# A change to a kernel

A Trainium2 kernel in Tile for eight cores. Each change is traced through the code before it is run; then its result is given, and at the end why.

## The kernel

This version passes the check below. Parts that the changes do not touch are left out, as marked.

~~~python
import numpy as np
import ml_dtypes
from concourse import mybir
import concourse.bass as bass
F32 = mybir.dt.float32
BF = mybir.dt.bfloat16
I16 = mybir.dt.int16
AF = mybir.ActivationFunctionType
OP = mybir.AluOpType
AX = mybir.AxisListType
GROUPS = [list(range(8))]
ALL8 = ("core_a", "core_b", "hbm")
NB, L, S, D, H, DI = 4, 112, 375, 256, 16, 768
ST = 3
SP = S // ST
QMAX = 32767.0
def input_shard_spec():
    return {
        "x": (ALL8, None, None),
        "ctx_1024": (ALL8, None, None),
        "L0_ffn_w_gate": (ALL8, None),
        "L0_ffn_w_up": (ALL8, None),
        "L0_ffn_w_down": (None, ALL8),
    }
# ... lines 25 to 44 left out
ZFOLD = ["PDP", "DPD", "PDP", "PDX"]
ORDER = """
# ... lines 47 to 64 left out
class Plan:
    def __init__(self):
        self.tasks = {}
    def add(self, name, eng, dur, fn, **_):
        assert name not in self.tasks
        self.tasks[name] = (eng if isinstance(eng, str) else next(iter(eng)), fn)
    def emit(self):
        done = set()
        for word in ORDER.split():
            name, _, e = word.partition(":")
            eng, fn = self.tasks[name]
            fn({"A": "ACT", "D": "DVE", "P": "POOL", "": eng}[e])
            done.add(name)
        assert done == set(self.tasks)
def kernel(tc, ins, outs):
# ... lines 80 to 85 left out
    w_loc = nc.dram_tensor("ffn_gu_loc", [128, 384], BF)
    w_all = nc.dram_tensor("ffn_gu_all", [8, 128, 384], BF)
    d_loc = nc.dram_tensor("ffn_d_loc", [96, 256], BF)
    d_all = nc.dram_tensor("ffn_d_all", [8, 96, 256], BF)
    from contextlib import ExitStack
    with ExitStack() as es:
        cp = es.enter_context(tc.tile_pool(name="cp", bufs=1))
        wk = es.enter_context(tc.tile_pool(name="wk", bufs=2))
        sm = es.enter_context(tc.tile_pool(name="sm", bufs=8))
        as_ = ExitStack()
        ap = as_.enter_context(tc.tile_pool(name="ap", bufs=1))
        aw = as_.enter_context(tc.tile_pool(name="aw", bufs=2))
        U32 = mybir.dt.uint32
        junk = ap.tile([128, 512], BF, name="junk")
        nc.vector.memset(junk[:].bitcast(U32), 0)
        wpad = ap.tile([128, 2, 2, H, 32], BF, name="wpad")
        nc.gpsimd.memset(wpad[:].rearrange("p a k h e -> p (a k h) e")[:, :, 16:32].bitcast(U32), 0)
        bqrow = ap.tile([1, H, 32], BF, name="bqrow")
        nc.vector.memset(bqrow[:], 1.0)
        vs = ap.tile([L, NB, H, 17], BF, name="vs")
        nc.gpsimd.memset(vs[:].rearrange("p b h d -> p (b h) d")[:, :, 16:17], 1.0)
        vcd = ap.tile([SP, NB, ST, 8, 3, 16], BF, name="vcd")
        nc.gpsimd.memset(vcd[:].rearrange("p b t a c d -> p (b t a) c d")[:, :, 1].bitcast(U32), 0)
        neghalf = cp.tile([128, 1], F32, name="neghalf")
        nc.gpsimd.memset(neghalf[:], -0.5)
        fw = ap.tile([128, 704], BF, name="fw")
        nc.gpsimd.memset(fw[:].bitcast(U32), 0)
        xs = cp.tile([L + 1, NB, D], BF, name="xs")
        nc.sync.dma_start(out=xs[:L], in_=g("x").rearrange("b p c -> p b c"))
        identb_t = cp.tile([128, 128], BF, name="identb")
        nc.scalar.dma_start(out=identb_t[:], in_=c1_d[:])
        identb = identb_t[:]
        def wload(eng, name):
            t = cp.tile([128, 2, D], BF, name="w_" + name)
            eng.dma_start(out=t[:], in_=g(name).rearrange("(k p) n -> p k n", p=128))
            return t
# ... lines 122 to 124 left out
        c2 = cp.tile([128, 4 * L + L + 2], BF, name="c2")
# ... lines 126 to 130 left out
        ctxs = ap.tile([SP, NB, ST, D], BF, name="ctxs")
        def ctx_load(b):
            nc.sync.dma_start(out=ctxs[:, b], in_=g("ctx_1024")[b].rearrange("(p t) c -> p t c", t=ST))
        ctx_load(0)
        wk_c = wload(nc.sync, "L0_xattn_Wk")
        brow = cp.tile([128, 2, D], BF, name="brow")
# ... lines 137 to 139 left out
        bcol16 = cp.tile([128, 2], BF, name="bcol16")
# ... lines 141 to 148 left out
        x1 = cp.tile([L + 1, NB, D], BF, name="x1")
# ... lines 150 to 153 left out
        identf_t = cp.tile([128, 128], F32, name="identf")
        nc.gpsimd.tensor_copy(identf_t[:], identb)
        identf = identf_t[:]
        bqp = cp.tile([128, 4], F32, name="bqp")
        bcol = cp.tile([128, 2], F32, name="bcol")
        xT = ap.tile([128, 2, NB * L], BF, name="xT")
        ctxT = ap.tile([128, 2, NB, ST, SP], BF, name="ctxT")
        qT = ap.tile([128, 4, NB * L], BF, name="qT")
        kT = ap.tile([128, 4, NB * L], BF, name="kT")
        kcT = ap.tile([128, 2, NB, ST, SP], BF, name="kcT")
        vc = ap.tile([SP, NB, ST, D], BF, name="vc")
        rzs = ap.tile([L, NB, H], F32, name="rzs")
        zc = ap.tile([SP, NB, ST, 2, 4, 2], F32, name="zc")
        x2 = cp.tile([L, NB, D], F32, name="x2")
        x2m = cp.tile([L, NB], F32, name="x2m")
        x2T = cp.tile([128, 2, NB * L], F32, name="x2T")
        wg = cp.tile([128, 4, 8, 96], BF, name="wg")
        wd = cp.tile([128, 6, D], BF, name="wd")
        ps1 = ExitStack()
        pmm = ps1.enter_context(tc.tile_pool(name="pmm", bufs=4, space=bass.MemoryType.PSUM))
        psc = ps1.enter_context(tc.tile_pool(name="psc", bufs=2, space=bass.MemoryType.PSUM))
        def mm_tile(shape, dt=F32):
            return pmm.tile(shape, dt, name="mm", tag="mm")
        def warm(n, src, pool_tile):
            for _ in range(n):
                nc.tensor.matmul(pool_tile[:, :512], src[:, 0:128], src[:, 0:512], start=True, stop=True)
        ones_c = cp.tile([1, 1], BF, name="ones_c")
        nc.vector.memset(ones_c[:], 1.0)
        dummy = cp.tile([1, 1], F32, name="dummy")
        nc.scalar.activation(dummy[:], ones_c[:], AF.Exp)
        PLAN = Plan()
        add = PLAN.add
        P_ = {}
        W_ = {}
        def mm(tok, shape, dt=F32):
            P_[tok] = mm_tile(shape, dt)
            return P_[tok]
        def copy(e, dst, src_):
            if e == "ACT":
                nc.scalar.copy(dst, src_)
            else:
                nc.vector.tensor_copy(dst, src_)
        mmul = nc.tensor.matmul
        def t_warm(e):
            warm(5, junk, mm("warm", [128, 512]))
# ... lines 199 to 201 left out
        def f(e):
            p = mm("bqc", [128, 4])
            for m in range(4):
                mmul(p[:, m:m + 1], bqrow[:, m * 4:(m + 1) * 4].rearrange("p h e -> p (h e)"), ones_c[:], start=True, stop=True)
# ... lines 206 to 208 left out
            def f(e, k=k):
                tp = mm(f"xt{k}", [128, NB * L], BF)
                for b in range(NB):
                    nc.tensor.transpose(tp[:, b * L:(b + 1) * L], xs[:L, b, k * 128:(k + 1) * 128], identb[:L, :L])
# ... lines 213 to 215 left out
            add(f"wpad{i}", "DVE", 202, lambda e, i=i, w=w: nc.vector.tensor_copy(wpad[:, i, :, :, 0:16], w[:].rearrange("p k (h d) -> p k h d", h=H)), at=3700)
        add("bcol", "DVE", 70, lambda e: nc.vector.tensor_copy(bcol[:], bcol16[:]), at=6000)
        for m in range(4):
            for i, nm in enumerate("qk"):
                def f(e, m=m, i=i, nm=nm):
                    p = mm(f"p{nm}{m}", [128, NB, L])
                    for k in range(2):
                        mmul(p[:].rearrange("p b j -> p (b j)"), wpad[:, i, k].rearrange("p h e -> p (h e)")[:, m * 128:(m + 1) * 128], xT[:, k], start=k == 0, stop=k == 1)
                add(f"p{nm}{m}", "PE", 380, f, deps=["xT0", "xT1", f"wpad{i}"], alloc=("mm", f"p{nm}{m}"), at=5150)
            add(f"qT{m}", "ACT", 518, lambda e, m=m: nc.scalar.activation(qT[:, m], P_[f"pq{m}"][:].rearrange("p b j -> p (b j)"), AF.Identity, bias=bqp[:, m:m + 1], scale=1.0), deps=["bqp"], uses=[f"pq{m}"])
            add(f"kT{m}", "DVE", 535, lambda e, m=m: nc.vector.tensor_tensor(kT[:, m].rearrange("p (b j) -> p b j", b=NB), P_[f"pk{m}"][:], kb[:, m].unsqueeze(1).to_broadcast([128, NB, L]), OP.add), uses=[f"pk{m}"])
        def vsl(t, h):
            v = t.rearrange("p a c d -> p a (c d)")
            return v[:, h // 2, 16 * (h % 2):16 * (h % 2) + 32]
        sp16 = lambda a: a.rearrange("p (h d) -> p h d", h=H)
        sp4 = lambda a: a.rearrange("p (a c d) -> p a c d", a=8, c=2)
        def add_ln(pre, py_tok, b, dst, deps_dst):
            def f1(e):
                W_[pre + "st"] = sm.tile([L, 6], F32, name="st")
                nc.vector.bn_stats(W_[pre + "st"][:], P_[py_tok][:])
            def f2(e):
                W_[pre + "ag"] = sm.tile([L, 2], F32, name="ag")
                nc.vector.bn_aggr(W_[pre + "ag"][:], W_[pre + "st"][:])
            def f3(e):
                W_[pre + "ve"] = sm.tile([L, 1], F32, name="ve")
                nc.vector.tensor_scalar(W_[pre + "ve"][:], W_[pre + "ag"][:, 1:2], 1e-5, None, OP.add)
            def f4(e):
                W_[pre + "rs"] = sm.tile([L, 1], F32, name="rs")
                nc.gpsimd.tensor_tensor(W_[pre + "rs"][:], W_[pre + "ve"][:], neghalf[:L], OP.pow)
            def f5(e):
                nc.vector.tensor_scalar(dst, P_[py_tok][:], W_[pre + "ag"][:, 0:1], W_[pre + "rs"][:], OP.subtract, OP.mult)
# ... lines 247 to 253 left out
        for b in range(NB):
            bs = slice(b * L, (b + 1) * L)
            def f(e, b=b, bs=bs):
                pv = mm(f"pv{b}", [L, D])
                for k in range(2):
                    mmul(pv[:], xT[:, k, bs], wv_s[:, k], start=k == 0, stop=k == 1)
            add(f"pv{b}", "PE", 220, f, deps=["xT0", "xT1"], alloc=("mm", f"pv{b}"), at=6500)
            add(f"vs{b}", "DVE", 335, lambda e, b=b: nc.vector.tensor_tensor(vs[:, b, :, 0:16], sp16(P_[f"pv{b}"][:]), sp16(brow[:L, 0]), OP.add), uses=[f"pv{b}"], at=6500)
            for gp in range(2):
                def f(e, b=b, gp=gp, bs=bs):
                    sp = psc.tile([128, 2, 512], F32, name="sc", tag="sc")
                    P_[f"ss{b}{gp}"] = sp
                    for m in range(4):
                        for gg in range(2):
                            r = 32 * (gp * 2 + gg)
                            mmul(sp[:L, gg, m * L:(m + 1) * L], kT[r:r + 32, m, bs], qT[r:r + 32, m, bs], start=True, stop=True)
                def fe(e, b=b, gp=gp):
                    if b not in e_s:
                        e_s[b] = ap.tile([L, 4, 4, L], BF, name=f"e_s{b}")
                    nc.scalar.activation(e_s[b][:, gp * 2:gp * 2 + 2].rearrange("p g m q -> p g (m q)"), P_[f"ss{b}{gp}"][:L, :, :4 * L], AF.Exp, scale=0.25)
                add(f"ss{b}{gp}", "PE", 240, f, mode="r32", deps=[f"qT{m}" for m in range(4)] + [f"kT{m}" for m in range(4)], alloc=("sc", f"ss{b}{gp}"))
                add(f"se{b}{gp}", "ACT", 798, fe, uses=[f"ss{b}{gp}"])
            def f(e, b=b):
                uz = mm(f"uz{b}", [L, H, 17])
                for h in range(H):
                    mmul(uz[:, h], e_s[b][:, h % 4, h // 4], vs[:, b, h], start=True, stop=True)
            add(f"uz{b}", "PE", 1000, f, deps=[f"se{b}0", f"se{b}1", f"vs{b}"], alloc=("mm", f"uz{b}"))
            add(f"rs{b}", "DVE", 169, lambda e, b=b: nc.vector.reciprocal(rzs[:, b], P_[f"uz{b}"][:, :, 16]), uses=[f"uz{b}"])
            def f(e, b=b):
                W_[f"an{b}"] = aw.tile([L, H, 16], BF, name="an", bufs=4)
                nc.vector.tensor_tensor(W_[f"an{b}"][:], P_[f"uz{b}"][:, :, 0:16], rzs[:, b].unsqueeze(2).to_broadcast([L, H, 16]), OP.mult)
            add(f"an{b}", "DVE", 330, f, deps=[f"rs{b}"], uses=[f"uz{b}"])
            def f(e, b=b):
                tp = mm(f"at_{b}", [128, 2, L], BF)
                an = W_[f"an{b}"][:].rearrange("p h d -> p (h d)")
                for k in range(2):
                    nc.tensor.transpose(tp[:, k], an[:, k * 128:(k + 1) * 128], identb[:L, :L])
            add(f"at_{b}", "PE", 110, f, deps=[f"an{b}"], alloc=("mm", f"at_{b}"))
            def f(e, b=b):
                W_[f"at{b}"] = aw.tile([128, 2, L], BF, name="at", bufs=4)
                copy(e, W_[f"at{b}"][:], P_[f"at_{b}"][:])
            add(f"at{b}", {"DVE": 181, "ACT": 260}, 0, f, uses=[f"at_{b}"])
            def f(e, b=b):
                py = mm(f"py{b}", [L, D])
                for k in range(2):
                    mmul(py[:], W_[f"at{b}"][:, k], wo_s[:, k], start=k == 0, stop=False)
                mmul(py[:], ia[:L + 1], xs[:, b], start=False, stop=True)
            add(f"py{b}", "PE", 330, f, deps=[f"at{b}"], alloc=("mm", f"py{b}"))
            add_ln(f"s{b}", f"py{b}", b, x1[:L, b], [])
            def f(e, b=b):
                tp = mm(f"x1t{b}", [128, 2, L], BF)
                for k in range(2):
                    nc.tensor.transpose(tp[:, k], x1[:L, b, k * 128:(k + 1) * 128], identb[:L, :L])
            add(f"x1t{b}", "PE", 110, f, deps=[f"s{b}ln"], alloc=("mm", f"x1t{b}"))
            def f(e, b=b):
                W_[f"x1T{b}"] = aw.tile([128, 2, L], BF, name="x1T", bufs=4)
                copy(e, W_[f"x1T{b}"][:], P_[f"x1t{b}"][:])
            add(f"x1T{b}", {"DVE": 181, "ACT": 260}, 0, f, uses=[f"x1t{b}"])
            def f(e, b=b):
                pq = mm(f"pc{b}", [128, 2, L])
                for m in range(2):
                    for k in range(2):
                        mmul(pq[:, m], wq_c[:, k, m * 128:(m + 1) * 128], W_[f"x1T{b}"][:, k], start=k == 0, stop=k == 1)
            add(f"pc{b}", "PE", 200, f, deps=[f"x1T{b}"], alloc=("mm", f"pc{b}"))
            def f(e, b=b):
                q = ap.tile([128, 2, 2, L], BF, name=f"qc{b}")
                nc.vector.tensor_tensor(q[:], P_[f"pc{b}"][:].unsqueeze(2).to_broadcast([128, 2, 2, L]), mask.unsqueeze(1).unsqueeze(3).to_broadcast([128, 2, 2, L]), OP.mult)
                qc[b] = q
# ... lines 322 to 324 left out
                def f(e, b=b, k=k):
                    tp = mm(f"ct{b}{k}", [128, ST, 128], BF)
                    for t in range(ST):
                        nc.tensor.transpose(tp[:, t, :SP], ctxs[:, b, t, k * 128:(k + 1) * 128], identb[:SP, :SP])
# ... lines 329 to 331 left out
                def f(e, b=b, m=m):
                    pk = mm(f"ck{b}{m}", [128, ST * SP])
                    for k in range(2):
                        mmul(pk[:], wk_c[:, k, m * 128:(m + 1) * 128], ctxT[:, k, b].rearrange("p t s -> p (t s)"), start=k == 0, stop=k == 1)
                def fk(e, b=b, m=m):
                    dst, src_ = kcT[:, m, b].rearrange("p t s -> p (t s)"), P_[f"ck{b}{m}"][:]
                    if e == "ACT":
                        nc.scalar.activation(dst, src_, AF.Identity, bias=bcol[:, m:m + 1], scale=1.0)
                    else:
                        nc.vector.tensor_scalar(dst, src_, bcol[:, m:m + 1], None, OP.add)
# ... lines 342 to 344 left out
                def f(e, b=b, t=t):
                    pv = mm(f"cv{b}{t}", [SP, D])
                    for k in range(2):
                        mmul(pv[:], ctxT[:, k, b, t], wv_c[:, k], start=k == 0, stop=k == 1)
                add(f"cv{b}{t}", "PE", 220, f, deps=[f"cT{b}0", f"cT{b}1"], alloc=("mm", f"cv{b}{t}"))
                add(f"vc{b}{t}", "DVE", 335, lambda e, b=b, t=t: nc.vector.tensor_tensor(vc[:, b, t], P_[f"cv{b}{t}"][:], brow[:SP, 1], OP.add), uses=[f"cv{b}{t}"])
            for t in range(ST):
                for gp in range(2):
                    def f(e, b=b, t=t, gp=gp):
                        sp = psc.tile([128, 2, 512], F32, name="sc", tag="sc")
                        P_[f"cs{b}{t}{gp}"] = sp
                        for m in range(2):
                            for gg in range(2):
                                r = 32 * (gp * 2 + gg)
                                mmul(sp[:SP, gg, m * 2 * L:(m + 1) * 2 * L], kcT[r:r + 32, m, b, t], qc[b][r:r + 32, m].rearrange("p a l -> p (a l)"), start=True, stop=True)
                    def fe(e, b=b, t=t, gp=gp):
                        if b not in e_c:
                            e_c[b] = ap.tile([SP, ST, 4, 2, 2, L], BF, name=f"e_c{b}")
                        nc.scalar.activation(e_c[b][:, t, gp * 2:gp * 2 + 2].rearrange("p g m a l -> p g (m a l)"), P_[f"cs{b}{t}{gp}"][:SP, :, :4 * L], AF.Exp, scale=0.25)
# ... lines 364 to 368 left out
                def f(e, b=b, t=t):
                    W_[f"zf{b}{t}"] = aw.tile([SP, H, 56], BF, name="zf", bufs=4)
                    ev = e_c[b][:, t].rearrange("p g m a l -> p (g m a) l")
                    (nc.gpsimd if e == "POOL" else nc.vector).tensor_tensor(W_[f"zf{b}{t}"][:], ev[:, :, 0:56], ev[:, :, 56:112], OP.add)
                if hv:
                    add(f"zf{b}{t}", {"POOL": 1829} if zm == "P" else {"DVE": 535}, 0, f, deps=[f"ce{b}{t}0", f"ce{b}{t}1"])
                def f(e, b=b, t=t, nj=nj):
                    pz = mm(f"cz{b}{t}", [128, H, 14])
                    ev = W_[f"zf{b}{t}"][:] if nj == 4 else e_c[b][:, t].rearrange("p g m a l -> p (g m a) l")
                    for c in range(nj):
                        mmul(pz[:], identb[:SP, :], ev[:, :, c * 14:(c + 1) * 14], start=c == 0, stop=c == nj - 1)
                add(f"cz{b}{t}", "PE", 120 * nj, f, deps=[f"zf{b}{t}"] if hv else [f"ce{b}{t}0", f"ce{b}{t}1"], alloc=("mm", f"cz{b}{t}"))
                def f(e, b=b, t=t):
                    nc.vector.tensor_reduce(zc[:, b, t].rearrange("p m g a -> p g m a"), P_[f"cz{b}{t}"][:SP].rearrange("p (g m a) j -> p g m a j", g=4, m=2), AX.X, OP.add)
                add(f"zr{b}{t}", "DVE", 298, f, uses=[f"cz{b}{t}"])
                def f(e, b=b, t=t):
                    W_[f"rz{b}{t}"] = aw.tile([SP, H], F32, name="rzc", bufs=12)
                    nc.vector.reciprocal(W_[f"rz{b}{t}"][:], zc[:, b, t].rearrange("p m g a -> p (m g a)"))
                add(f"rz{b}{t}", "DVE", 169, f, deps=[f"zr{b}{t}"])
                def f(e, b=b, t=t):
                    r4 = W_[f"rz{b}{t}"][:].rearrange("p (a c) -> p a c", c=2).unsqueeze(3).to_broadcast([SP, 8, 2, 16])
                    ins = (nc.gpsimd if e == "POOL" else nc.vector).tensor_tensor(vcd[:, b, t, :, 0:3:2, :], vc[:, b, t].rearrange("p (a c d) -> p a c d", a=8, c=2), r4, OP.mult)
                    if e == "POOL":
                        last_pool[0] = ins.ins
                add(f"vd{b}{t}", {"POOL": 569, "DVE": 330}, 0, f, deps=[f"rz{b}{t}", f"vc{b}{t}"])
            def av(u, m, t, b=b):
                for gg in range(4):
                    for p2 in range(2):
                        mmul(u[32 * gg:32 * gg + 32], vsl(vcd[:, b, t], m * 8 + gg * 2 + p2), e_c[b][:, t, gg, m, p2], start=t == 0 and p2 == 0, stop=t == 2 and p2 == 1, tile_position=(0, 32 * gg))
            if b < NB - 1:
                def f(e, b=b, av=av):
                    u = mm(f"cu{b}", [128, 2, L])
                    for m in range(2):
                        for gg in range(4):
                            for i, (t, p2) in enumerate((t, p2) for t in range(ST) for p2 in range(2)):
                                mmul(u[32 * gg:32 * gg + 32, m], vsl(vcd[:, b, t], m * 8 + gg * 2 + p2), e_c[b][:, t, gg, m, p2], start=i == 0, stop=i == 5, tile_position=(0, 32 * gg))
# ... lines 405 to 410 left out
                        def f(e, b=b, t=t, m=m, av=av):
                            if t == 0:
                                mm(f"cu{b}{m}", [128, L])
                            av(P_[f"cu{b}{m}"], m, t)
# ... lines 415 to 417 left out
            def f(e, b=b):
                W_[f"ca{b}"] = aw.tile([128, 2, L], BF, name="atc", bufs=4)
                if b < NB - 1:
                    copy(e, W_[f"ca{b}"][:], P_[f"cu{b}"][:])
                else:
                    nc.vector.tensor_copy(W_[f"ca{b}"][:, 0], P_[f"cu{b}0"][:])
                    nc.vector.tensor_copy(W_[f"ca{b}"][:, 1], P_[f"cu{b}1"][:])
            add(f"ca{b}", {"DVE": 181, "ACT": 260} if b < NB - 1 else {"DVE": 250}, 0, f, uses=toks, deps=last)
            def f(e, b=b):
                py = mm(f"cy{b}", [L, D])
                for k in range(2):
                    mmul(py[:], W_[f"ca{b}"][:, k], wo_c[:, k], start=k == 0, stop=False)
                mmul(py[:], ia[:L + 1], x1[:, b], start=False, stop=True)
            add(f"cy{b}", "PE", 330, f, deps=[f"ca{b}"], alloc=("mm", f"cy{b}"))
            add_ln(f"c{b}", f"cy{b}", b, x2[:, b], [])
            add(f"xm{b}", "DVE", 331, lambda e, b=b: nc.vector.tensor_reduce(x2m[:, b:b + 1], x2[:, b], AX.X, OP.max, apply_absolute_value=True), deps=[f"c{b}ln"])
            def f(e, b=b):
                tp = mm(f"x2t{b}", [128, 2, L])
                for k in range(2):
                    nc.tensor.transpose(tp[:, k], x2[:, b, k * 128:(k + 1) * 128], identf[:L, :L])
# ... lines 438 to 440 left out
        am = ap.tile([128, 22], F32, name="am")
        ws = ap.tile([128, 22], F32, name="ws")
        wi = ap.tile([128, 22], F32, name="wi")
        wqi = ap.tile([128, 22, 32], I16, name="wqi")
        wdq = ap.tile([128, 22, 32], BF, name="wdq")
        gup = ap.tile([128, 2, 2, 96], BF, name="gup")
        dnp = ap.tile([96, 2, 128], BF, name="dnp")
# ... lines 448 to 452 left out
        add("wqi", "POOL", 1315, lambda e: nc.gpsimd.tensor_tensor(wqi[:], fwv, bc3(wi[:]), OP.mult), deps=["wi"])
        add("wdq", "POOL", 1315, lambda e: nc.gpsimd.tensor_tensor(wdq[:], wqi[:], bc3(ws[:]), OP.mult), deps=["wqi"])
        def f(e):
            tpw = mm("tpw", [128, 2, 2, 96], BF)
            for k in range(2):
                for u in range(2):
                    nc.tensor.transpose(tpw[:, k, u], wdf[0:96, u * 256 + k * 128:u * 256 + (k + 1) * 128], identb[:96, :96])
        add("tpw", "PE", 200, f, deps=["wdq"], alloc=("mm", "tpw"))
        add("gup", {"DVE": 270, "ACT": 380}, 0, lambda e: copy(e, gup[:], P_["tpw"][:]), uses=["tpw"])
        def f(e):
            tpd = mm("tpd", [96, 2, 128], BF)
            for k in range(2):
                nc.tensor.transpose(tpd[:, k], wdf[:, 512 + k * 96:512 + (k + 1) * 96], identb)
        add("tpd", "PE", 120, f, deps=["wdq"], alloc=("mm", "tpd"))
        add("dnp", {"DVE": 200, "ACT": 280}, 0, lambda e: copy(e, dnp[:], P_["tpd"][:]), uses=["tpd"])
        def f(e):
            nc.sync.dma_start(out=w_loc[:], in_=gup[:].rearrange("p k u c -> p (k u c)"))
            nc.sync.dma_start(out=d_loc[:], in_=dnp[:].rearrange("p k c -> p (k c)"))
        add("wst", "SP", 1200, f, deps=["gup", "dnp"])
        def f(e):
            with tc.collective(replica_groups=GROUPS, shared_outs=[w_all[:], d_all[:]], sems=1) as cc:
                (recv,) = cc.sems
                i1 = cc.remote_dma_broadcast_einops(w_all[:].flatten(), w_loc[:].flatten(), remote_sem=recv, repeat="R c -> S (R c)")
                i2 = cc.remote_dma_broadcast_einops(d_all[:].flatten(), d_loc[:].flatten(), remote_sem=recv, repeat="R c -> S (R c)")
                cc.wait_inc(recv, i1 + i2, acquire=[w_all[:], d_all[:]])
        add("wbc", "POOL", 600, f, deps=["wst", "wst_"])
        add("wst_", "DMA", 2500, lambda e: None, deps=["wst"])
        add("wuse", "DMA", 18000, lambda e: None, deps=["wbc"])
        def f(e):
            for k4 in range(4):
                nc.sync.dma_start(out=wg[:, k4], in_=w_all[:, :, k4 * 96:(k4 + 1) * 96].rearrange("r p c -> p r c"))
            nc.sync.dma_start(out=wd[:], in_=d_all[:].rearrange("r i n -> (r i) n").rearrange("(j p) n -> p j n", p=128))
        add("wld", "SP", 3000, f, deps=["wbc"])
        ET = mybir.EngineType
        with tc.manual_schedule(engines={ET.PE, ET.Activation, ET.DVE, ET.Pool}):
            PLAN.emit()
        tc.hold_ready_signals(GROUPS, last_pool[0])
        ps1.close()
        as_.close()
        fp = es.enter_context(tc.tile_pool(name="fp", bufs=1, reuse_waits="tile"))
        pf = es.enter_context(tc.tile_pool(name="pf", bufs=6, space=bass.MemoryType.PSUM, reuse_waits="tile"))
        pe = es.enter_context(tc.tile_pool(name="pe", bufs=2, space=bass.MemoryType.PSUM, reuse_waits="tile"))
        ones_q = cp.tile([4, 128], F32, name="ones_q")
        nc.gpsimd.memset(ones_q[:], 1.0 / QMAX)
        def gmax(mx, n, name):
            P = mx.shape[0]
            tp = pe.tile([n, 128], F32, name="ex", tag="ex")
            nc.tensor.transpose(tp[:, :P], mx, identf[:P, :P])
            snd = cp.tile([n, 1], F32, name="snd_" + name)
            nc.vector.tensor_reduce(snd[:], tp[:, :P], AX.X, OP.max)
            rcv = cp.tile([n, 8], F32, name="rcv_" + name)
            with tc.collective(replica_groups=GROUPS, shared_outs=[rcv[:]], sems=1) as cc:
                (rs_,) = cc.sems
                inc = cc.remote_dma_broadcast_einops(rcv[:], snd[:], remote_sem=rs_, repeat="R p f -> S p (R f)")
                cc.wait_inc(rs_, inc, acquire=[rcv[:]])
            m = cp.tile([128, n], F32, name="m_" + name)
            bc = pe.tile([128, n, 8], F32, name="ex3", tag="ex")
            if n == 1:
                rhs = rcv[:]
            else:
                dg = cp.tile([n, n, 8], F32, name="dg_" + name)
                nc.vector.tensor_tensor(dg[:], rcv[:].unsqueeze(1).to_broadcast([n, n, 8]), identf[:n, :n].unsqueeze(2).to_broadcast([n, n, 8]), OP.mult)
                rhs = dg[:].rearrange("p a r -> p (a r)")
            nc.tensor.matmul(bc[:].rearrange("p a r -> p (a r)"), ones_q[:n], rhs, start=True, stop=True)
            nc.vector.tensor_reduce(m[:], bc[:], AX.X, OP.max)
            return m
        N = NB * L
        V = nc.vector
        small = lambda name: fp.tile([128, 1], F32, name=name)
        mx1 = sm.tile([L, 1], F32, name="mx1")
        V.tensor_reduce(mx1[:], x2m[:], AX.X, OP.max)
        sgd = fp.tile([1, 1], F32, name="sgd")
        nc.scalar.activation(sgd[:], mx1[0:1], AF.Sigmoid)
        mq1 = gmax(mx1[:], 1, "x")
        x2h = fp.tile([L, NB, D], BF, name="x2h")
        nc.scalar.copy(x2h[:], x2[:])
        x2l = fp.tile([L, NB, D], BF, name="x2l")
        nc.gpsimd.tensor_tensor(x2l[:], x2[:], x2h[:], OP.subtract)
        fj = fp.tile([128, 512], BF, name="fjunk")
        nc.gpsimd.memset(fj[:].bitcast(U32), 0)
        warm(9, fj, pf.tile([128, 512], F32, name="pt", tag="pt"))
        s1 = small("s1")
        V.tensor_scalar(s1[:], mq1[:], 1e-12, None, OP.max)
        i1_ = small("i1")
        V.reciprocal(i1_[:], s1[:])
        xqi = fp.tile([128, 2, N], I16, name="xqi")
        xqb = fp.tile([128, 2, N], BF, name="xqb")
        for k in range(2):
            if k == 0:
                V.tensor_scalar(xqi[:, k], x2T[:, k], i1_[:], None, OP.mult)
            else:
                nc.scalar.activation(xqi[:, k], x2T[:, k], AF.Copy, scale=i1_[:])
            V.tensor_scalar(xqb[:, k], xqi[:, k], s1[:], None, OP.mult)
        gu = [fp.tile([128, 6, N], BF, name="gate_b"), fp.tile([128, 6, N], BF, name="up_b")]
        sg0 = fp.tile([128, 6, N], BF, name="sg0")
        aa = [fp.tile([128, 2, 2, N], BF, name=f"aa{c}") for c in range(3)]
        ab = [fp.tile([128, 2, 2, N], BF, name=f"ab{c}") for c in range(3)]
        ta = [fp.tile([128, 2, N], BF, name=f"ta{c}") for c in range(3)]
        tb = [fp.tile([128, 2, N], BF, name=f"tb{c}") for c in range(3)]
        m4 = fp.tile([128, 4], F32, name="m4")
        flat = lambda t: t.rearrange("p a b -> p (a b)")
        def fold(t3, name, dst):
            a = fp.tile([128, 2, N], BF, name="f0" + name)
            V.tensor_tensor(flat(a[:]), flat(t3[0][:]), flat(t3[1][:]), OP.max)
            b = fp.tile([128, 2, N], BF, name="f1" + name)
            V.tensor_tensor(flat(b[:]), flat(a[:]), flat(t3[2][:]), OP.max)
            n = N
            v = b
            for lvl in range(2):
                n //= 2
                w = fp.tile([128, 2, n], BF, name=f"f{lvl + 2}" + name)
                V.tensor_tensor(w[:], v[:, :, 0:n], v[:, :, n:2 * n], OP.max)
                v = w
            V.tensor_reduce(dst, v[:], AX.X, OP.max)
        for c in range(3):
            for u in range(2):
                for j in (2 * c, 2 * c + 1):
                    pt = pf.tile([128, N], F32, name="pt", tag="pt")
                    for k in range(2):
                        nc.tensor.matmul(pt[:], wg[:, 2 * k + u].rearrange("p r c -> p (r c)")[:, j * 128:(j + 1) * 128], xqb[:, k], start=k == 0, stop=k == 1)
                    nc.scalar.copy(gu[u][:, j], pt[:])
                    if u == 0:
                        nc.scalar.activation(sg0[:, j], pt[:], AF.Sigmoid)
            pr = slice(2 * c, 2 * c + 2)
            for u in range(2):
                V.tensor_scalar(flat(aa[c][:, u]).bitcast(I16), flat(gu[u][:, pr]).bitcast(I16), 0x7FFF, None, OP.bitwise_and)
                if u == 0:
                    V.tensor_tensor(flat(ab[c][:, 0]), flat(aa[c][:, 0]), flat(sg0[:, pr]), OP.mult)
            (nc.gpsimd if c < 2 else V).tensor_tensor(flat(ab[c][:, 1]), flat(ab[c][:, 0]), flat(aa[c][:, 1]), OP.mult)
            V.tensor_tensor(ta[c][:], aa[c][:, :, 0], aa[c][:, :, 1], OP.max)
            V.tensor_tensor(tb[c][:], ab[c][:, :, 0], ab[c][:, :, 1], OP.max)
        fold(ta, "a", m4[:, 0:2])
        fold(tb, "b", m4[:, 2:4])
        mq = gmax(m4[:], 4, "f")
        warm(7, fj, pf.tile([128, 512], F32, name="pt", tag="pt"))
        s2 = fp.tile([128, 2], F32, name="s2")
        V.tensor_scalar(s2[:], mq[:, 0:2], 1e-12, None, OP.max)
        i2_ = fp.tile([128, 2], F32, name="i2")
        V.reciprocal(i2_[:], s2[:])
        s3, s4, f3, f4, t3, t4 = (small(n) for n in ("s3", "s4", "f3", "f4", "t3", "t4"))
        def scales():
            V.scalar_tensor_tensor(s3[:], mq[:, 0:1], 2.5e-5, mq[:, 2:3], OP.mult, OP.add)
            V.scalar_tensor_tensor(t4[:], mq[:, 0:1], 0.8, s3[:], OP.mult, OP.add)
            V.tensor_scalar(s3[:], s3[:], 1e-12, None, OP.max)
            V.scalar_tensor_tensor(t4[:], t4[:], mq[:, 1:2], mq[:, 3:4], OP.mult, OP.add)
            V.reciprocal(f3[:], s3[:])
            V.tensor_scalar(s4[:], t4[:], 1e-12, None, OP.max)
            V.scalar_tensor_tensor(f3[:], s2[:, 0:1], 1.0 / 65536.0, f3[:], OP.mult, OP.mult)
            V.reciprocal(f4[:], s4[:])
            V.scalar_tensor_tensor(f4[:], s3[:], s2[:, 1:2], f4[:], OP.mult, OP.mult)
        gi = fp.tile([128, 6, N], I16, name="gi")
        ui = fp.tile([128, 6, N], I16, name="ui")
        sg = fp.tile([128, 6, N], BF, name="sg")
        si = fp.tile([128, 6, N], mybir.dt.uint16, name="si")
        g2 = fp.tile([128, 6, N], BF, name="g2")
        g3 = fp.tile([128, 6, N], I16, name="g3")
        o = fp.tile([128, 6, N], BF, name="o")
        oi = fp.tile([128, 6, N], I16, name="oi")
        ob = fp.tile([128, 6, N], BF, name="ob")
        wds = fp.tile([128, 6, D], BF, name="wds")
        py = [pf.tile([L, D], F32, name="py", tag="pt") for b in range(NB)]
        for b in range(NB):
            nc.tensor.matmul(py[b][:], identb[:L, :L], x2h[:, b], start=True, stop=False)
            nc.tensor.matmul(py[b][:], identb[:L, :L], x2l[:, b], start=False, stop=False)
        for c in range(3):
            fl = lambda t: flat(t[:, 2 * c:2 * c + 2])
            V.tensor_scalar(fl(gi), fl(gu[0]), i2_[:, 0:1], None, OP.mult)
            nc.scalar.activation(fl(sg), fl(gi), AF.Sigmoid, scale=s2[:, 0:1])
            nc.scalar.activation(fl(ui), fl(gu[1]), AF.Copy, scale=i2_[:, 1:2])
            if c == 0:
                scales()
        nc.scalar.activation(flat(wds[:]), flat(wd[:]), AF.Copy, scale=s4[:])
        for c in range(3):
            fl = lambda t: flat(t[:, 2 * c:2 * c + 2])
            V.tensor_scalar(fl(si), fl(sg), 65536.0, 65535.0, OP.mult, OP.min)
            V.tensor_tensor(fl(g2), fl(si), fl(gi), OP.mult)
            V.tensor_scalar(fl(g3), fl(g2), f3[:], None, OP.mult)
            V.tensor_tensor(fl(o), fl(g3), fl(ui), OP.mult)
            V.tensor_scalar(fl(oi), fl(o), f4[:], None, OP.mult)
            (nc.gpsimd if c < 1 else V).tensor_copy(fl(ob), fl(oi))
            for b in range(NB):
                for j in (2 * c, 2 * c + 1):
                    nc.tensor.matmul(py[b][:], ob[:, j, b * L:(b + 1) * L], wds[:, j], start=False, stop=j == 5)
        yb = fp.tile([L, NB, D], BF, name="yb")
        for b in range(NB):
            st = sm.tile([L, 6], F32, name="st")
            V.bn_stats(st[:], py[b][:])
            ag = sm.tile([L, 2], F32, name="ag")
            V.bn_aggr(ag[:], st[:])
            rs = sm.tile([L, 1], F32, name="rs")
            ve = sm.tile([L, 1], F32, name="ve")
            V.tensor_scalar(ve[:], ag[:, 1:2], 1e-5, None, OP.add)
            nc.gpsimd.tensor_tensor(rs[:], ve[:], neghalf[:L], OP.pow)
            if b % 2:
                nm = sm.tile([L, 1], F32, name="nm")
                V.scalar_tensor_tensor(nm[:], ag[:, 0:1], -1.0, rs[:], OP.mult, OP.mult)
                nc.scalar.activation(yb[:, b], py[b][:], AF.Identity, bias=nm[:], scale=rs[:])
            else:
                V.tensor_scalar(yb[:, b], py[b][:], ag[:, 0:1], rs[:], OP.subtract, OP.mult)
        ya = fp.tile([L, 8, NB * D], BF, name="ya")
        with tc.collective(replica_groups=GROUPS, shared_outs=[ya[:]], sems=1) as cc:
            (rs_,) = cc.sems
            inc = cc.remote_dma_broadcast_einops(ya[:], yb[:].rearrange("p b c -> p (b c)"), remote_sem=rs_, repeat="R p f -> S p R f")
            cc.wait_inc(rs_, inc, acquire=[ya[:]])
        ov = out.rearrange("(r b) p c -> p r b c", r=8)
        for r in range(8):
            eng = nc.sync if r % 2 == 0 else nc.scalar
            eng.dma_start(out=ov[:, r], in_=ya[:, r].rearrange("p (b c) -> p b c", b=NB))
~~~

## The check

Each version is built for the chip and then run in the instruction-level simulator with its race detector on. The run must end, and the outputs must be finite and agree with the reference within bounds. A version can fail by a data race, a semaphore race, a deadlock, NaN or inf, wrong values, a read of memory that it has not written, or a refusal by the build. The simulator fills memory that was never written with NaN and refuses most reads of bytes that still belong to an earlier tile. Tile gives a tile its slot at its first write; tiles of one tag take their slots in the order in which the code first writes them, while other ready work may be reordered; a deadlock over slots is found when the kernel is built. The race detector takes semaphore waits and drains, with what follows from them, as order. Queue order serves between TensorE's matmuls and transposes, except in the row-tile case below; on another engine it does not order a compute instruction's write after an earlier compute instruction's read, whatever the distance. It also counts as data races, when nothing orders them, two engines on one PSUM bank and 32-partition quadrant, reads included; two matmuls from different row tiles of one tiling mode into one bank and quadrant; and two Pool instructions in which different Q7 cores both read or both write the same 16 partitions, the cores being counted from each operand's start partition. A wait on an engine's compute instruction covers its earlier compute instructions. Most reads of SBUF or PSUM bytes last written under another tensor's name are refused, padding included.

## Change 1, to the kernel above

~~~diff
--- before.py
+++ after.py
@@ -516,139 +516,175 @@
             nc.tensor.matmul(bc[:].rearrange("p a r -> p (a r)"), ones_q[:n], rhs, start=True, stop=True)
             nc.vector.tensor_reduce(m[:], bc[:], AX.X, OP.max)
             return m
-        N = NB * L
-        V = nc.vector
-        small = lambda name: fp.tile([128, 1], F32, name=name)
-        mx1 = sm.tile([L, 1], F32, name="mx1")
-        V.tensor_reduce(mx1[:], x2m[:], AX.X, OP.max)
-        sgd = fp.tile([1, 1], F32, name="sgd")
-        nc.scalar.activation(sgd[:], mx1[0:1], AF.Sigmoid)
-        mq1 = gmax(mx1[:], 1, "x")
-        x2h = fp.tile([L, NB, D], BF, name="x2h")
-        nc.scalar.copy(x2h[:], x2[:])
-        x2l = fp.tile([L, NB, D], BF, name="x2l")
-        nc.gpsimd.tensor_tensor(x2l[:], x2[:], x2h[:], OP.subtract)
-        fj = fp.tile([128, 512], BF, name="fjunk")
-        nc.gpsimd.memset(fj[:].bitcast(U32), 0)
-        warm(9, fj, pf.tile([128, 512], F32, name="pt", tag="pt"))
-        s1 = small("s1")
-        V.tensor_scalar(s1[:], mq1[:], 1e-12, None, OP.max)
-        i1_ = small("i1")
-        V.reciprocal(i1_[:], s1[:])
-        xqi = fp.tile([128, 2, N], I16, name="xqi")
-        xqb = fp.tile([128, 2, N], BF, name="xqb")
-        for k in range(2):
-            if k == 0:
-                V.tensor_scalar(xqi[:, k], x2T[:, k], i1_[:], None, OP.mult)
-            else:
-                nc.scalar.activation(xqi[:, k], x2T[:, k], AF.Copy, scale=i1_[:])
-            V.tensor_scalar(xqb[:, k], xqi[:, k], s1[:], None, OP.mult)
-        gu = [fp.tile([128, 6, N], BF, name="gate_b"), fp.tile([128, 6, N], BF, name="up_b")]
-        sg0 = fp.tile([128, 6, N], BF, name="sg0")
-        aa = [fp.tile([128, 2, 2, N], BF, name=f"aa{c}") for c in range(3)]
-        ab = [fp.tile([128, 2, 2, N], BF, name=f"ab{c}") for c in range(3)]
-        ta = [fp.tile([128, 2, N], BF, name=f"ta{c}") for c in range(3)]
-        tb = [fp.tile([128, 2, N], BF, name=f"tb{c}") for c in range(3)]
-        m4 = fp.tile([128, 4], F32, name="m4")
-        flat = lambda t: t.rearrange("p a b -> p (a b)")
-        def fold(t3, name, dst):
-            a = fp.tile([128, 2, N], BF, name="f0" + name)
-            V.tensor_tensor(flat(a[:]), flat(t3[0][:]), flat(t3[1][:]), OP.max)
-            b = fp.tile([128, 2, N], BF, name="f1" + name)
-            V.tensor_tensor(flat(b[:]), flat(a[:]), flat(t3[2][:]), OP.max)
-            n = N
-            v = b
-            for lvl in range(2):
-                n //= 2
-                w = fp.tile([128, 2, n], BF, name=f"f{lvl + 2}" + name)
-                V.tensor_tensor(w[:], v[:, :, 0:n], v[:, :, n:2 * n], OP.max)
-                v = w
-            V.tensor_reduce(dst, v[:], AX.X, OP.max)
-        for c in range(3):
-            for u in range(2):
+        with tc.manual_schedule(engines={ET.PE, ET.Activation, ET.DVE, ET.Pool}):
+            N = NB * L
+            V = nc.vector
+            small = lambda name: fp.tile([128, 1], F32, name=name)
+            mx1 = sm.tile([L, 1], F32, name="mx1")
+            V.tensor_reduce(mx1[:], x2m[:], AX.X, OP.max)
+            sgd = fp.tile([1, 1], F32, name="sgd")
+            nc.scalar.activation(sgd[:], mx1[0:1], AF.Sigmoid)
+            mq1 = gmax(mx1[:], 1, "x")
+            fj = fp.tile([128, 512], BF, name="fjunk")
+            nc.gpsimd.memset(fj[:].bitcast(U32), 0)
+            warm(5, fj, pf.tile([128, 512], F32, name="pt", tag="pt"))
+            s1 = small("s1")
+            V.tensor_scalar(s1[:], mq1[:], 1e-12, None, OP.max)
+            i1_ = small("i1")
+            V.reciprocal(i1_[:], s1[:])
+            xqi = fp.tile([128, 2, N], I16, name="xqi")
+            xqb = fp.tile([128, 2, N], BF, name="xqb")
+            for k in range(2):
+                if k == 0:
+                    V.tensor_scalar(xqi[:, k], x2T[:, k], i1_[:], None, OP.mult)
+                else:
+                    nc.scalar.activation(xqi[:, k], x2T[:, k], AF.Copy, scale=i1_[:])
+                V.tensor_scalar(xqb[:, k], xqi[:, k], s1[:], None, OP.mult)
+            x2h = fp.tile([L, NB, D], BF, name="x2h")
+            nc.gpsimd.tensor_copy(x2h[:], x2[:])
+            x2l = fp.tile([L, NB, D], BF, name="x2l")
+            nc.gpsimd.tensor_tensor(x2l[:], x2[:], x2h[:], OP.subtract)
+            gu = [fp.tile([128, 6, N], BF, name="gate_b"), fp.tile([128, 6, N], BF, name="up_b")]
+            sg0 = fp.tile([128, 6, N], BF, name="sg0")
+            aa = [fp.tile([128, 2, 2, N], BF, name=f"aa{c}") for c in range(3)]
+            ab = [fp.tile([128, 2, 2, N], BF, name=f"ab{c}") for c in range(3)]
+            ta = [fp.tile([128, 2, N], BF, name=f"ta{c}") for c in range(3)]
+            tb = [fp.tile([128, 2, N], BF, name=f"tb{c}") for c in range(3)]
+            m4 = fp.tile([128, 4], F32, name="m4")
+            flat = lambda t: t.rearrange("p a b -> p (a b)")
+            fa = [fp.tile([128, 2, N >> max(0, i - 1)], BF, name=f"fa{i}") for i in range(4)]
+            fb = [fp.tile([128, 2, N >> max(0, i - 1)], BF, name=f"fb{i}") for i in range(4)]
+            mul = lambda eng, o_, x_, y_: eng.tensor_tensor(flat(o_), flat(x_), flat(y_), OP.mult)
+            def tmax(o_, x_, y_):
+                V.tensor_tensor(o_, x_, y_, OP.max)
+            def absv(c, u):
+                V.tensor_scalar(flat(aa[c][:, u]).bitcast(I16), flat(gu[u][:, 2 * c:2 * c + 2]).bitcast(I16), 0x7FFF, None, OP.bitwise_and)
+            def halves(f, dst):
+                tmax(f[2][:], f[1][:, :, 0:N // 2], f[1][:, :, N // 2:N])
+                tmax(f[3][:], f[2][:, :, 0:N // 4], f[2][:, :, N // 4:N // 2])
+                V.tensor_reduce(dst, f[3][:], AX.X, OP.max)
+            for c in range(3):
+                pts = {}
+                for u in (1, 0):
+                    for j in (2 * c, 2 * c + 1):
+                        pts[u, j] = pf.tile([128, N], F32, name="pt", tag="pt")
+                        for k in range(2):
+                            nc.tensor.matmul(pts[u, j][:], wg[:, 2 * k + u].rearrange("p r c -> p (r c)")[:, j * 128:(j + 1) * 128], xqb[:, k], start=k == 0, stop=k == 1)
+                        nc.scalar.copy(gu[u][:, j], pts[u, j][:])
                 for j in (2 * c, 2 * c + 1):
-                    pt = pf.tile([128, N], F32, name="pt", tag="pt")
-                    for k in range(2):
-                        nc.tensor.matmul(pt[:], wg[:, 2 * k + u].rearrange("p r c -> p (r c)")[:, j * 128:(j + 1) * 128], xqb[:, k], start=k == 0, stop=k == 1)
-                    nc.scalar.copy(gu[u][:, j], pt[:])
-                    if u == 0:
-                        nc.scalar.activation(sg0[:, j], pt[:], AF.Sigmoid)
-            pr = slice(2 * c, 2 * c + 2)
-            for u in range(2):
-                V.tensor_scalar(flat(aa[c][:, u]).bitcast(I16), flat(gu[u][:, pr]).bitcast(I16), 0x7FFF, None, OP.bitwise_and)
-                if u == 0:
-                    V.tensor_tensor(flat(ab[c][:, 0]), flat(aa[c][:, 0]), flat(sg0[:, pr]), OP.mult)
-            (nc.gpsimd if c < 2 else V).tensor_tensor(flat(ab[c][:, 1]), flat(ab[c][:, 0]), flat(aa[c][:, 1]), OP.mult)
-            V.tensor_tensor(ta[c][:], aa[c][:, :, 0], aa[c][:, :, 1], OP.max)
-            V.tensor_tensor(tb[c][:], ab[c][:, :, 0], ab[c][:, :, 1], OP.max)
-        fold(ta, "a", m4[:, 0:2])
-        fold(tb, "b", m4[:, 2:4])
-        mq = gmax(m4[:], 4, "f")
-        warm(7, fj, pf.tile([128, 512], F32, name="pt", tag="pt"))
-        s2 = fp.tile([128, 2], F32, name="s2")
-        V.tensor_scalar(s2[:], mq[:, 0:2], 1e-12, None, OP.max)
-        i2_ = fp.tile([128, 2], F32, name="i2")
-        V.reciprocal(i2_[:], s2[:])
-        s3, s4, f3, f4, t3, t4 = (small(n) for n in ("s3", "s4", "f3", "f4", "t3", "t4"))
-        def scales():
-            V.scalar_tensor_tensor(s3[:], mq[:, 0:1], 2.5e-5, mq[:, 2:3], OP.mult, OP.add)
-            V.scalar_tensor_tensor(t4[:], mq[:, 0:1], 0.8, s3[:], OP.mult, OP.add)
-            V.tensor_scalar(s3[:], s3[:], 1e-12, None, OP.max)
-            V.scalar_tensor_tensor(t4[:], t4[:], mq[:, 1:2], mq[:, 3:4], OP.mult, OP.add)
-            V.reciprocal(f3[:], s3[:])
-            V.tensor_scalar(s4[:], t4[:], 1e-12, None, OP.max)
-            V.scalar_tensor_tensor(f3[:], s2[:, 0:1], 1.0 / 65536.0, f3[:], OP.mult, OP.mult)
-            V.reciprocal(f4[:], s4[:])
-            V.scalar_tensor_tensor(f4[:], s3[:], s2[:, 1:2], f4[:], OP.mult, OP.mult)
-        gi = fp.tile([128, 6, N], I16, name="gi")
-        ui = fp.tile([128, 6, N], I16, name="ui")
-        sg = fp.tile([128, 6, N], BF, name="sg")
-        si = fp.tile([128, 6, N], mybir.dt.uint16, name="si")
-        g2 = fp.tile([128, 6, N], BF, name="g2")
-        g3 = fp.tile([128, 6, N], I16, name="g3")
-        o = fp.tile([128, 6, N], BF, name="o")
-        oi = fp.tile([128, 6, N], I16, name="oi")
-        ob = fp.tile([128, 6, N], BF, name="ob")
-        wds = fp.tile([128, 6, D], BF, name="wds")
-        py = [pf.tile([L, D], F32, name="py", tag="pt") for b in range(NB)]
-        for b in range(NB):
-            nc.tensor.matmul(py[b][:], identb[:L, :L], x2h[:, b], start=True, stop=False)
-            nc.tensor.matmul(py[b][:], identb[:L, :L], x2l[:, b], start=False, stop=False)
-        for c in range(3):
-            fl = lambda t: flat(t[:, 2 * c:2 * c + 2])
-            V.tensor_scalar(fl(gi), fl(gu[0]), i2_[:, 0:1], None, OP.mult)
-            nc.scalar.activation(fl(sg), fl(gi), AF.Sigmoid, scale=s2[:, 0:1])
-            nc.scalar.activation(fl(ui), fl(gu[1]), AF.Copy, scale=i2_[:, 1:2])
-            if c == 0:
-                scales()
-        nc.scalar.activation(flat(wds[:]), flat(wd[:]), AF.Copy, scale=s4[:])
-        for c in range(3):
-            fl = lambda t: flat(t[:, 2 * c:2 * c + 2])
-            V.tensor_scalar(fl(si), fl(sg), 65536.0, 65535.0, OP.mult, OP.min)
-            V.tensor_tensor(fl(g2), fl(si), fl(gi), OP.mult)
-            V.tensor_scalar(fl(g3), fl(g2), f3[:], None, OP.mult)
-            V.tensor_tensor(fl(o), fl(g3), fl(ui), OP.mult)
-            V.tensor_scalar(fl(oi), fl(o), f4[:], None, OP.mult)
-            (nc.gpsimd if c < 1 else V).tensor_copy(fl(ob), fl(oi))
+                    nc.scalar.activation(sg0[:, j], pts[0, j][:], AF.Sigmoid)
+                sgc = sg0[:, 2 * c:2 * c + 2]
+                absv(c, 1)
+                absv(c, 0)
+                tmax(ta[c][:], aa[c][:, :, 0], aa[c][:, :, 1])
+                if c == 1:
+                    tmax(flat(fa[0][:]), flat(ta[0][:]), flat(ta[1][:]))
+                mul(V, ab[c][:, 0], aa[c][:, 0], sgc)
+                if c < 2:
+                    mul(nc.gpsimd, ab[c][:, 1], ab[c][:, 0], aa[c][:, 1])
+                else:
+                    mul(V, ab[c][:, 1], ab[c][:, 0], aa[c][:, 1])
+                    tmax(tb[0][:], ab[0][:, :, 0], ab[0][:, :, 1])
+                    tmax(flat(fa[1][:]), flat(fa[0][:]), flat(ta[2][:]))
+                    tmax(tb[2][:], ab[2][:, :, 0], ab[2][:, :, 1])
+                    tmax(flat(fb[0][:]), flat(tb[0][:]), flat(tb[2][:]))
+                    halves(fa, m4[:, 0:2])
+                    tmax(tb[1][:], ab[1][:, :, 0], ab[1][:, :, 1])
+                    tmax(flat(fb[1][:]), flat(fb[0][:]), flat(tb[1][:]))
+                    halves(fb, m4[:, 2:4])
+            mq = gmax(m4[:], 4, "f")
+            s2 = fp.tile([128, 2], F32, name="s2")
+            V.tensor_scalar(s2[:], mq[:, 0:2], 1e-12, None, OP.max)
+            i2_ = fp.tile([128, 2], F32, name="i2")
+            V.reciprocal(i2_[:], s2[:])
+            s3, s4, f3, f4, t3, t4 = (small(n) for n in ("s3", "s4", "f3", "f4", "t3", "t4"))
+            def scales():
+                V.scalar_tensor_tensor(s3[:], mq[:, 0:1], 2.5e-5, mq[:, 2:3], OP.mult, OP.add)
+                V.scalar_tensor_tensor(t4[:], mq[:, 0:1], 0.8, s3[:], OP.mult, OP.add)
+                V.tensor_scalar(s3[:], s3[:], 1e-12, None, OP.max)
+                V.scalar_tensor_tensor(t4[:], t4[:], mq[:, 1:2], mq[:, 3:4], OP.mult, OP.add)
+                V.reciprocal(f3[:], s3[:])
+                V.tensor_scalar(s4[:], t4[:], 1e-12, None, OP.max)
+                V.scalar_tensor_tensor(f3[:], s2[:, 0:1], 1.0 / 65536.0, f3[:], OP.mult, OP.mult)
+                V.reciprocal(f4[:], s4[:])
+                V.scalar_tensor_tensor(f4[:], s3[:], s2[:, 1:2], f4[:], OP.mult, OP.mult)
+            gi = fp.tile([128, 6, N], I16, name="gi")
+            ui = fp.tile([128, 6, N], I16, name="ui")
+            sg = fp.tile([128, 6, N], BF, name="sg")
+            si = fp.tile([128, 6, N], mybir.dt.uint16, name="si")
+            g2 = fp.tile([128, 6, N], BF, name="g2")
+            g3 = fp.tile([128, 6, N], I16, name="g3")
+            o = fp.tile([128, 6, N], BF, name="o")
+            oi = fp.tile([128, 6, N], I16, name="oi")
+            ob = fp.tile([128, 6, N], BF, name="ob")
+            wds = fp.tile([128, 6, D], BF, name="wds")
+            py = [pf.tile([L, D], F32, name="py", tag="pt") for b in range(NB)]
             for b in range(NB):
-                for j in (2 * c, 2 * c + 1):
-                    nc.tensor.matmul(py[b][:], ob[:, j, b * L:(b + 1) * L], wds[:, j], start=False, stop=j == 5)
-        yb = fp.tile([L, NB, D], BF, name="yb")
-        for b in range(NB):
-            st = sm.tile([L, 6], F32, name="st")
-            V.bn_stats(st[:], py[b][:])
-            ag = sm.tile([L, 2], F32, name="ag")
-            V.bn_aggr(ag[:], st[:])
-            rs = sm.tile([L, 1], F32, name="rs")
-            ve = sm.tile([L, 1], F32, name="ve")
-            V.tensor_scalar(ve[:], ag[:, 1:2], 1e-5, None, OP.add)
-            nc.gpsimd.tensor_tensor(rs[:], ve[:], neghalf[:L], OP.pow)
-            if b % 2:
-                nm = sm.tile([L, 1], F32, name="nm")
-                V.scalar_tensor_tensor(nm[:], ag[:, 0:1], -1.0, rs[:], OP.mult, OP.mult)
-                nc.scalar.activation(yb[:, b], py[b][:], AF.Identity, bias=nm[:], scale=rs[:])
-            else:
-                V.tensor_scalar(yb[:, b], py[b][:], ag[:, 0:1], rs[:], OP.subtract, OP.mult)
+                nc.tensor.matmul(py[b][:], identb[:L, :L], x2h[:, b], start=True, stop=False)
+                nc.tensor.matmul(py[b][:], identb[:L, :L], x2l[:, b], start=False, stop=False)
+            fl = lambda t, c: flat(t[:, 2 * c:2 * c + 2])
+            quant = lambda o_, x_, f: V.tensor_scalar(o_, x_, f, None, OP.mult)
+            quant(fl(gi, 0), fl(gu[0], 0), i2_[:, 0:1])
+            quant(fl(gi, 1), fl(gu[0], 1), i2_[:, 0:1])
+            for c in range(2):
+                nc.scalar.activation(fl(sg, c), fl(gi, c), AF.Sigmoid, scale=s2[:, 0:1])
+            nc.scalar.activation(fl(gi, 2), fl(gu[0], 2), AF.Copy, scale=i2_[:, 0:1])
+            nc.scalar.activation(fl(sg, 2), fl(gi, 2), AF.Sigmoid, scale=s2[:, 0:1])
+            nc.scalar.activation(fl(ui, 1), fl(gu[1], 1), AF.Copy, scale=i2_[:, 1:2])
+            nc.scalar.activation(fl(ui, 2), fl(gu[1], 2), AF.Copy, scale=i2_[:, 1:2])
+            nc.scalar.activation(flat(wds[:]), flat(wd[:]), AF.Copy, scale=s4[:])
+            scales()
+            quant(fl(ui, 0), fl(gu[1], 0), i2_[:, 1:2])
+            def sig_int(c):
+                V.tensor_scalar(fl(si, c), fl(sg, c), 65536.0, 65535.0, OP.mult, OP.min)
+            def silu(eng, c):
+                eng.tensor_tensor(fl(g2, c), fl(si, c), fl(gi, c), OP.mult)
+            def times_up(c):
+                V.tensor_tensor(fl(o, c), fl(g3, c), fl(ui, c), OP.mult)
+            sig_int(0)
+            silu(V, 0)
+            sig_int(1)
+            silu(V, 1)
+            quant(fl(g3, 0), fl(g2, 0), f3[:])
+            times_up(0)
+            quant(fl(oi, 0), fl(o, 0), f4[:])
+            sig_int(2)
+            silu(V, 2)
+            V.tensor_copy(fl(ob, 0), fl(oi, 0))
+            quant(fl(g3, 1), fl(g2, 1), f3[:])
+            quant(fl(g3, 2), fl(g2, 2), f3[:])
+            times_up(1)
+            times_up(2)
+            quant(fl(oi, 1), fl(o, 1), f4[:])
+            quant(fl(oi, 2), fl(o, 2), f4[:])
+            V.tensor_copy(fl(ob, 1), fl(oi, 1))
+            V.tensor_copy(fl(ob, 2), fl(oi, 2))
+            warm(8, g2[:, 0:2].rearrange("p a b -> p (a b)"), pf.tile([128, 512], F32, name="pt", tag="pt"))
+            for c in range(3):
+                for b in range(NB):
+                    for j in (2 * c, 2 * c + 1):
+                        nc.tensor.matmul(py[b][:], ob[:, j, b * L:(b + 1) * L], wds[:, j], start=False, stop=j == 5)
+            yb = fp.tile([L, NB, D], BF, name="yb")
+            st = fp.tile([L, NB, 6], F32, name="st3")
+            ag = fp.tile([L, NB, 2], F32, name="ag3")
+            ve = fp.tile([L, NB], F32, name="ve3")
+            rs = fp.tile([L, NB], F32, name="rs3")
+            nm = fp.tile([L, NB], F32, name="nm3")
+            for h in range(2):
+                for b in (2 * h, 2 * h + 1):
+                    V.bn_stats(st[:, b], py[b][:])
+                for b in (2 * h, 2 * h + 1):
+                    V.bn_aggr(ag[:, b], st[:, b])
+                hs = slice(2 * h, 2 * h + 2)
+                V.tensor_scalar(ve[:, hs], ag[:, hs, 1], 1e-5, None, OP.add)
+                nc.gpsimd.tensor_tensor(rs[:, hs], ve[:, hs], neghalf[:L].to_broadcast([L, 2]), OP.pow)
+            for b in range(NB):
+                if b % 2:
+                    V.scalar_tensor_tensor(nm[:, b:b + 1], ag[:, b, 0:1], -1.0, rs[:, b:b + 1], OP.mult, OP.mult)
+                    nc.scalar.activation(yb[:, b], py[b][:], AF.Identity, bias=nm[:, b:b + 1], scale=rs[:, b:b + 1])
+            for b in range(NB):
+                if b % 2 == 0:
+                    V.tensor_scalar(yb[:, b], py[b][:], ag[:, b, 0:1], rs[:, b:b + 1], OP.subtract, OP.mult)
         ya = fp.tile([L, 8, NB * D], BF, name="ya")
         with tc.collective(replica_groups=GROUPS, shared_outs=[ya[:]], sems=1) as cc:
             (rs_,) = cc.sems
~~~

### Trace

**Step 1. The hunk, in order.**
- The tail from `N = NB * L` to the last `yb` write moves into `with tc.manual_schedule(engines={ET.PE, ET.Activation, ET.DVE, ET.Pool})`.
- `x2h` moves from ScalarE to Pool, after the `xqb` loop. The first `warm` falls from 9 to 5, and `warm(7, ...)` after the second `gmax` goes.
- `fold` becomes `fa`, `fb`, `tmax` and `halves`. Gate and up are produced in the order `u in (1, 0)`, with four `pt` tiles alive per trip.
- The second stage is unrolled: `gi`, `sg`, `ui`, `wds`, then `scales()`, then the `si` to `ob` chain and `warm(8, g2...)`.
- The final norm uses `st3`, `ag3`, `ve3`, `rs3`, `nm3` in `fp`, with Pool `pow` over two columns.

**Step 2. The manual region.** Within it each engine keeps the order in which the code writes its instructions. `ET` is bound before the first region, so the name resolves. The question for every later step is whether each read has its producer earlier in the text.

**Step 3. `x2h` on Pool.** `nc.gpsimd.tensor_copy(x2h[:], x2[:])` has SBUF on both sides; the Trainium skill's GPSIMD page forbids only PSUM to that engine. `x2l` then reads `x2h` on the same partitions 0 to 111, so each Q7 core reads what it wrote itself. `py` matmuls read both tiles later in the text. Nothing is left open here.

**Step 4. PSUM slots.** `pf` has 6 banks and `pe` 2, a total of 8. A `[128, 448]` F32 tile takes 1792 bytes, so one bank. Could four live `pts` starve PE?
- The warm tile takes one slot. Trip c=0 takes four: (1,0), (1,1), (0,0), (0,1).
- ScalarE copies all four and then runs two Sigmoids; the (1, j) tiles are freed at their copies, and (0, j) at their Sigmoids.
- Trip c=1 takes the spare and freed slots. Its matmuls wait only on instructions earlier in the text.
- Trip c=2 is the same. Then `py` takes four slots, and the last warm tile a fifth.

No cycle forms, since every wait points backwards in the text.

**Step 5. The folds.** `N >> max(0, i - 1)` gives 448, 448, 224 and 112 for i = 0 to 3. `halves` writes `f[2]` from `f[1][:, :, 0:224]` and `[224:448]`, then `f[3]` from 0:112 and 112:224. Shapes match.
- At c=1, `fa[0]` takes `ta[0]` and `ta[1]`; at c=2, `fa[1]` adds `ta[2]`.
- `fb[0]` takes `tb[0]` and `tb[2]`, and `fb[1]` adds `tb[1]`, after Pool's `ab[1][:, 1]`, which appears a trip earlier.

All three chunks enter both maxima, and `m4[:, 0:2]` and `m4[:, 2:4]` are both written before `gmax`.

**Step 6. Second quantization, ScalarE's list.** In text order after `i2_`:
- `quant(fl(gi, 0), ...)` and `quant(fl(gi, 1), ...)` on VectorE, with `i2_` written by `V.reciprocal`.
- ScalarE: `sg` 0 and 1, `gi` 2, `sg` 2, `ui` 1, `ui` 2. Their scales `s2` and `i2_` are already written.
- ScalarE: `nc.scalar.activation(flat(wds[:]), flat(wd[:]), AF.Copy, scale=s4[:])`.
- Only after that comes `scales()`.

Who writes `s4` before the `wds` line? `s4` comes from `small("s4")`, which is an `fp.tile` call with no write. `def scales():` only defines the body. Its `V.tensor_scalar(s4[:], t4[:], 1e-12, None, OP.max)` is the sole write, and it is executed by the call on the line after `wds`. In the old text the call stood inside the loop at `if c == 0: scales()`, ahead of `wds`. The call has moved past its reader.

**Step 7. Does the dependency tracking repair that order?** Tile takes dependencies from the order in which accesses are traced. A read of `s4` traced before the write is recorded as a read with no producer; the later `tensor_scalar` becomes a write after a read. That makes VectorE wait for ScalarE, which is the reverse of what the data needs. ScalarE's activation therefore has no wait on `s4`, and keeps its place in the manual order.

The tile is also without a slot at that point, because a slot is given at first write. The bytes of `s4` are either never written or those of an earlier tile from the closed `ap` and `aw` pools. All 128 partitions of the pointer scalar are affected, on every schedule. The finding is a read of an unwritten tile.

**Step 8. Could this show as something else?** A NaN in `wds` would spread through `py`, but the read itself comes earlier. A deadlock would need `scales()` to feed something ahead of the activation on ScalarE, and nothing earlier there reads `f3`, `f4` or `s4`. A refusal at build for a read of a tile without a write is conceivable, and the printed lines do not settle which check speaks; the nature of the fault is the same read.

**Step 9. The `si` to `ob` chain.** `sig_int(c)` precedes `silu(V, c)` for c = 0, 1, 2. `quant(fl(ui, 0), ...)` precedes `times_up(0)`; `ui` 1 and 2 come from ScalarE earlier. `f3` and `f4` are written by `scales()` before their first use. `g2[:, 0:2]` flattens to 896 columns, enough for `src[:, 0:512]`, and both chunks are written. This part holds.

**Step 10. The final norm.** `ag[:, hs, 1]` is `[112, 2]`, matching `ve[:, hs]` and `neghalf[:L].to_broadcast([L, 2])`. For h=0 columns 0 and 1 are written, for h=1 columns 2 and 3, before any `yb` line. VectorE reads `py` 0 and 2 while ScalarE reads 1 and 3, which lie in different banks; each bank's `bn_stats` precedes ScalarE's read through `ag`, `rs` and `nm`. `st3` is a new name in `fp`, written before `bn_aggr`. It closes.

**Step 11. Weighing.** The left-out parts (`_consts`, `add_ln`) do not touch `s4`. The one fault is certain on every schedule: the `wds` activation takes `scale=s4[:]` ahead of the only write of `s4`. The forecast is a refused read of memory that was never written, or that still belongs to an earlier tile. The smaller alternatives are a builder refusal or NaN reported downstream.

Verdict before the run: it reads memory that it has not written, or goes out of bounds (chance of passing: 3 in 100).

### Result

The version read memory that it had not written, or went out of bounds.

~~~text
concourse.bass_interp.WorkerFailure: Worker process crashed during simulation: 1 (exit code 1), 2 (exit code 1), 3 (exit code 1), 4 (exit code 1), 5 (exit code 1), 6 (exit code 1), 7 (exit code 1), 8 (exit code 1)
Worker 1 raised RuntimeError: Attempt to read data for sbuf tensor s4_1452 (id: 180) accessed memory that's potentially conflicting with
- e_s2_378 (line 272, id: 55)
(The other workers' errors are in this exception's `raised`, and on stderr.)
~~~

## Trying a fix

Step 6 found it: the refused `s4_1452` is the `scale=s4[:]` of the `wds` activation, traced before `scales()`. The conflicting `e_s2_378` is an `ap` tile, the earlier owner step 7 allowed for. The call must precede its reader.

~~~diff
--- before.py
+++ after.py
@@ -633,6 +633,6 @@
             nc.scalar.activation(fl(ui, 1), fl(gu[1], 1), AF.Copy, scale=i2_[:, 1:2])
             nc.scalar.activation(fl(ui, 2), fl(gu[1], 2), AF.Copy, scale=i2_[:, 1:2])
+            scales()
             nc.scalar.activation(flat(wds[:]), flat(wd[:]), AF.Copy, scale=s4[:])
-            scales()
             quant(fl(ui, 0), fl(gu[1], 0), i2_[:, 1:2])
             def sig_int(c):
~~~

`s4` is now written before the activation is traced, so ScalarE waits for VectorE and the tile has its slot. The order on each engine is unchanged: `scales()` still stands between the second `gi` quantization and `quant(fl(ui, 0), ...)`. It reads only `mq` and `s2`, so no cycle arises, and no tile or space is added. The remaining risk is a second fault in the regrouped norm, which the failed run did not have to prove. Chance of passing: 88 in 100.

The patched version was refused by the build.

~~~text
(TensorTensor: I-409)Source Kernel "test_kernel:timed_kernel"File "kernel.py",line 453 [ERROR] [NCC_EBIR028] Integer TensorTensor operation mult requires matching dtypes for all operands, got in0=bfloat16 in1=float32 out=int16 - All operands of an integer TensorTensor operation on Pool must have the same dtype. Shift operations are the exception where in1 (shift amount) must be uint32.
~~~

### A second try, on top of the first

The first fault is gone: the message names no `s4`, and another fault now shows. Line 453 is the first line printed after "lines 448 to 452 left out", the task `wqi`. Its `nc.gpsimd.tensor_tensor(wqi[:], fwv, bc3(wi[:]), OP.mult)` has `in0=bfloat16`, `in1=float32` and, since `wqi` is I16, `out=int16`. The build wants one dtype in an integer TensorTensor on Pool. Neither the change nor the first try edits this line. The next line, `wdq`, also mixes dtypes on Pool, with I16 in and BF out, and may be refused likewise. A repair must keep the products and roundings without such a Pool instruction. VectorE already takes mixed dtypes in the tail, as `g2` and `quant` show, so both multiplications go there without a new tile.

~~~diff
--- before.py
+++ after.py
@@ -451,6 +451,6 @@
         add("wi", "DVE", 206, lambda e: nc.vector.reciprocal(wi[:], ws[:]), deps=["ws"])
         bc3 = lambda a: a.unsqueeze(2).to_broadcast([128, 22, 32])
-        add("wqi", "POOL", 1315, lambda e: nc.gpsimd.tensor_tensor(wqi[:], fwv, bc3(wi[:]), OP.mult), deps=["wi"])
-        add("wdq", "POOL", 1315, lambda e: nc.gpsimd.tensor_tensor(wdq[:], wqi[:], bc3(ws[:]), OP.mult), deps=["wqi"])
+        add("wqi", "DVE", 1315, lambda e: nc.vector.tensor_tensor(wqi[:], fwv, bc3(wi[:]), OP.mult), deps=["wi"])
+        add("wdq", "DVE", 1315, lambda e: nc.vector.tensor_tensor(wdq[:], wqi[:], bc3(ws[:]), OP.mult), deps=["wqi"])
         def f(e):
             tpw = mm("tpw", [128, 2, 2, 96], BF)
~~~

Both instructions leave Pool, so its dtype rule no longer meets them. `ORDER` still emits them at the same places, every wait points backwards, and no tile or space is added. The printed Pool multiplications that remain have float operands. The risks are a different rounding into `wqi`, a likely similar instruction in the left-out lines 448 to 452, and a fault that the refusal still hides, since it names one instruction only. The same rounding already serves `xqi` on VectorE, so that risk is small. Chance of passing: 77 in 100.

The patched version passed the check.

The pass confirms both patches together: the `s4` read is cured, and the dtype refusal is gone. That the refusal did not name `s4` was no proof that the first fault had gone; the pass is. Moving `wqi` alone was not run, so that `wdq` had to move is not proven; the patched version was not run on a chip. No order is added for its own sake. Given up is Pool's work on these products beside VectorE. The forecast's similar instruction in lines 448 to 452 was a guess at left-out lines. The second try's claim about `ORDER` also rests on left-out lines, since the list itself is not printed.

## Why change 1 failed

The deciding rule comes from the check: most reads of bytes that still belong to an earlier tile are refused, this one among them. The passing kernel was protected by `if c == 0:` in the first loop of the second quantization, which called `scales()` before `wds`.

The second rule comes from the build: all operands of an integer TensorTensor on Pool must have one dtype, shifts excepted. The change does not touch `wqi` and `wdq`, and the kernel above is stated to pass with both on Pool; the runs do not show why the refusal came only here.

A chip would be harmed by the first fault (not run). `wds` would be scaled by whatever bytes an earlier use left in the slot instead of `s4`, so the down projection would be wrong; this is inferred from the code and the message.

The trace in hindsight. Step 6 decided it, and step 7 carried it to the refused read; both hold. Step 11 slips in counting `add_ln` among the left-out parts, since all but its end is printed, and in naming `_consts`, which no printed line shows. Its "one fault" holds for `s4`, but the first try met a refusal of the `wqi` product, which no step looked at because the change leaves that line alone.

The recount agrees: widths 448, 448, 224 and 112, 1792 bytes per `pt` tile, 896 columns of `g2`, banks 6 and 2. The result settles the doubt of step 7: the bytes belonged to an earlier tile. For step 8, no refusal, deadlock or NaN was reported before the read; the refusal that came later concerns dtypes, not a read without a write. Step 2, on the order kept in the manual region, and step 7, on how a read without a producer is recorded, rested on inference. The patched version passed with steps 3, 4, 5, 9 and 10 left as the change wrote them.

To carry over. When a helper such as `scales()` is moved in a reordered tail, list every tile that it alone writes and check that its call still precedes each reader on every engine, since a read traced before the write gets no wait on it.
